# A change to a kernel

A Trainium2 kernel in raw Bass. Each change is traced through the code before it is run; then its result is given, and at the end why.

## The inputs

From the reference program:

~~~python
kernel_name = 'mk_decoder_postln_d2_seqx_r4_89a94b'
~~~

The reference program's inputs, by name, type and shape:

~~~text
x: float32 [8, 256, 512]
ctx_2048: float32 [8, 256, 512]
L0_attn_w_qkv: float32 [1536, 512]
L0_attn_w_out: float32 [512, 512]
L0_xattn_Wq: float32 [512, 512]
L0_xattn_bq: float32 [512]
L0_xattn_Wkv: float32 [512, 1024]
L0_xattn_bkv: float32 [1024]
L0_xattn_Wp: float32 [512, 512]
L0_xattn_bp: float32 [512]
L0_ffn_W0: float32 [2048, 512]
L0_ffn_bias0: float32 [2048]
L0_ffn_W1: float32 [512, 2048]
L0_ffn_bias1: float32 [512]
L1_attn_W_in: float32 [512, 1024]
L1_attn_conv_w: float32 [512, 512, 4]
L1_attn_conv_b: float32 [512]
L1_attn_W_x: float32 [512, 160]
L1_attn_W_dt: float32 [128, 512]
L1_attn_b_dt: float32 [512]
L1_attn_A_log: float32 [512, 16]
L1_attn_D: float32 [512]
L1_attn_W_out: float32 [512, 512]
L1_xattn_Wq: float32 [512, 512]
L1_xattn_Wg: float32 [512, 512]
L1_xattn_bg: float32 [512]
L1_xattn_Wkv: float32 [1024, 512]
L1_xattn_Wo: float32 [512, 512]
L1_ffn_gate: float32 [8, 512]
L1_ffn_expert_bias: float32 [8]
L1_ffn_w1: float32 [8, 256, 512]
L1_ffn_w2: float32 [8, 512, 256]
L1_ffn_w3: float32 [8, 256, 512]
L1_ffn_shared_w1: float32 [256, 512]
L1_ffn_shared_w2: float32 [512, 256]
L1_ffn_shared_w3: float32 [256, 512]
~~~

## The kernel

This version passes the check below. Parts that the changes do not touch are left out, as marked.

~~~python
from contextlib import ExitStack
import concourse.bass as bass
from concourse import mybir
F32 = mybir.dt.float32
F16 = mybir.dt.float16
BF16 = mybir.dt.bfloat16
I16 = mybir.dt.int16
ALU = mybir.AluOpType
ACT = mybir.ActivationFunctionType
AX = mybir.AxisListType
P = 128
B, S, D = 8, 256, 512
T = B * S
TT = T // P
TB = S // P
KD = D // P
H, HD = 16, 32
HQ = P // HD
EPS = 1e-5
SCALE = 1.0 / float(HD) ** 0.5
# ... lines 21 to 23 left out
ONE = 1
class Chain:
    def __init__(self, eng, sem, per=0, turn=0):
        self.eng, self.sem, self.per, self.turn, self.n = eng, sem, per, turn, 0
    def __call__(self, ins):
        self.n += 1
        ins.then_inc(self.sem, 1)
        self.eng.wait_ge(self.sem, ONE + self.turn * self.per + self.n)
    def end(self):
        assert self.n == self.per, (self.n, self.per)
def normalise(v, chain, y, out, ln, n):
    for t in range(TB):
        ins = v.bn_stats(ln.stats[:, t, :], y[:, t, :])
    chain(ins)
    v.sem_inc(ln.stats_seen, 1)
    for t in range(TB):
        ins = v.bn_aggr(ln.moments[:, t, :], ln.stats[:, t, :])
    chain(ins)
    v.tensor_scalar(ln.shifted[:, :], ln.moments[:, :, 1], EPS, None, ALU.add).then_inc(ln.shifted_ready, 1)
    v.wait_ge(ln.rstd_ready, ONE + n + 1)
    for t in range(TB):
        ins = v.tensor_scalar(out[:, t, :], y[:, t, :], ln.moments[:, t, 0:1], ln.rstd[:, t:t + 1],
                              ALU.subtract, ALU.mult)
# ... lines 47 to 50 left out
class Norm:
    def __init__(self, p):
        self.stats = p.sb("stats", [P, TB, 6])
        self.moments = p.sb("moments", [P, TB, 2])
        self.shifted = p.sb("shifted", [P, TB])
        self.rstd = p.sb("rstd", [P, TB])
        self.minus_half = p.sb("minus_half", [P, TB])
        self.stats_seen = p.sem("stats_seen")
        self.half_set = p.sem("half_set")
        self.shifted_ready = p.sem("shifted_ready")
        self.rstd_ready = p.sem("rstd_ready")
# ... lines 62 to 65 left out
def each(col, n):
    return col.rearrange("p (h o) -> p h o", o=1).to_broadcast([P, col.shape[-1], n])
# ... lines 68 to 72 left out
def to_features(pe, dst, w, at, xT, tiles=KD):
# ... lines 74 to 78 left out
def to_tokens(pe, dst, xT, w, at=0, width=D, tiles=KD, first=True, last=True):
# ... lines 80 to 91 left out
def stream(sp, load, store, first_loaded=False):
# ... lines 93 to 102 left out
class Phase:
    def __init__(self, nc, name):
        self.nc, self.name, self.stack, self.sems = nc, name, ExitStack(), []
# ... lines 106 to 109 left out
    def clear(self):
        self.nc.all_engine_barrier()
        nums = sorted(s.num for s in self.sems)
# ... lines 113 to 119 left out
    def sb(self, name, shape, dt=F32):
        return self.stack.enter_context(self.nc.sbuf_tensor(f"{self.name}_{name}", shape, dt))
    def ps(self, name, shape, dt=F32):
        return self.stack.enter_context(self.nc.psum_tensor(f"{self.name}_{name}", shape, dt))
    def sem(self, name, start=ONE):
        self.sems.append(self.stack.enter_context(self.nc.semaphore(f"{self.name}_{name}")))
        if start:
            self.nc.gpsimd.sem_inc(self.sems[-1], start)
        return self.sems[-1]
# ... lines 129 to 137 left out
def self_attention(nc, A, x_in, x_out):
    with Phase(nc, "sa") as p:
# ... lines 140 to 149 left out
        prob = [p.sb(f"prob{s}", [P, HQ, 3, P]) for s in (0, 1)]
        probT = [p.sb(f"probT{s}", [P, HQ, P]) for s in range(3)]
        top = p.sb("top", [P, HQ, 2])
        neg = [p.sb(f"neg{s}", [P, HQ, 2]) for s in (0, 1)]
        total = [p.sb(f"total{s}", [P, HQ, 2]) for s in (0, 1)]
        inv = p.sb("inv", [P, HQ, 2])
# ... lines 156 to 160 left out
        wide = p.ps("wide", [P, TB, D])
        sc = p.ps("sc", [P, 3, D])
        tp = p.ps("tp", [P, HQ, P])
# ... lines 164 to 175 left out
        block = p.block()
        def steps(eng, step, after_first=False):
# ... lines 178 to 188 left out
        def _(sp):
            sp.dma_start(ident[:, :], A["ident"]).then_inc(consts, 16)
            sp.dma_start(x[:, :, :], tokens(x_in, 0)).then_inc(x_loaded, 16)
            sp.dma_start(w_qkv[:, :, :], tiled(A["w_qkvT"])).then_inc(w_loaded, 16)
            sp.dma_start(mask[:, :, :], A["window_mask"]).then_inc(consts, 16)
            sp.dma_start(w_out[:, :, :], tiled(A["w_outT"])).then_inc(wo_loaded, 16)
            def step(n, s, has_y, back, has_a):
                if has_y:
                    sp.wait_ge(y_done, ONE + n - 1)
                    sp.dma_start(y[:, :, :], tokens(x_in, n - 1)).then_inc(res_loaded, 16)
                if has_a and not (isinstance(n, int) and n + 2 >= B):
                    sp.wait_ge(xT_ps, ONE + n + 2)
                    sp.dma_start(x[:, :, :], tokens(x_in, n + 2)).then_inc(x_loaded, 16)
                if has_y:
                    sp.wait_ge(y_done, ONE + n)
                    sp.dma_start(tokens(x_out, n - 1), y_out[:, :, :]).then_inc(stored, 16)
            steps(sp, step)
            sp.wait_ge(stored, ONE + 16 * B)
        @block.gpsimd
        def _(g):
            inverse_roots(g, ln)
        @block.tensor
        def _(pe):
            def scores(n, s, r):
# ... lines 213 to 223 left out
            def step(n, s, has_y, back, has_a):
                def values(r, between):
                    between(0)
                    pe.wait_ge(normed, ONE + n * HQ + r + 1)
                    for part in range(3):
                        pe.wait_ge(tp_sb, ONE + (n * HQ + r) * 3 + part)
# ... lines 230 to 244 left out
                def output(i):
                    if not has_y:
                        return
                    t, first = i // 2, i % 2 == 0
# ... lines 249 to 256 left out
                def turn_input():
# ... lines 258 to 262 left out
                    transpose_tokens(pe, as_features(wide), x, ident).then_inc(xT_ps, 1)
# ... lines 264 to 314 left out
        def _(act):
            def exps(n, s, r):
                act.wait_ge(neg_ready, ONE + n * HQ + r + 1)
                if not (isinstance(n, int) and n * HQ + r < 2):
                    act.wait_ge(tp_ps, ONE + (n * HQ + r - 1) * 3)
                for j in range(HQ):
                    act.activation(prob[r % 2][:, j, 0, :], masked[r % 2][:, j, 0, :], ACT.Exp, scale=SCALE,
                                   bias=neg[r % 2][:, j, 0:1], accum_out=total[r % 2][:, j, 0:1])
                    ins = act.activation(prob[r % 2][:, j, 1:3, :].rearrange("p a b -> p (a b)"),
                                         masked[r % 2][:, j, 1:3, :].rearrange("p a b -> p (a b)"), ACT.Exp,
                                         scale=SCALE, bias=neg[r % 2][:, j, 1:2],
                                         accum_out=total[r % 2][:, j, 1:2])
                ins.then_inc(prob_ready, 1)
            def step(n, s, has_y, back, has_a):
                copy = lambda dst, src: act.activation(flat(dst[:, :, :]), flat(src[:, :, :]), ACT.Copy)
                for r in range(HQ):
                    ahead(n, s, r + 1, back, has_a, exps) if back else None
                    if r == 0 and has_a:
                        act.wait_ge(xT_ps, ONE + n + 2)
                        copy(xT, wide).then_inc(xT_sb, 1)
                    if r == 1 and has_a:
                        act.wait_ge(q_ps, ONE + n + 2)
                        copy(q[1 - s], wide).then_inc(q_sb, 1)
                    if r == 2 and has_a:
                        act.wait_ge(k_ps, ONE + n + 2)
                        copy(k[1 - s], wide).then_inc(k_sb, 1)
                    if r == 3 and has_a:
                        act.wait_ge(v_ps, ONE + n + 2)
                        copy(val[1 - s], wide).then_inc(v_sb, 1)
                if back:
                    act.wait_ge(oT_ps, ONE + (n + 1) * HQ)
                    act.wait_ge(y_ps, ONE + n)
                    copy(oT, oT_psum).then_inc(oT_sb, 1)
# ... lines 348 to 351 left out
        def _(v):
            v.wait_ge(consts, ONE + 32)
            def soften(n, s, r):
# ... lines 355 to 364 left out
                v.sem_inc(sc_read, 1)
# ... lines 366 to 370 left out
            def divide(n, s, r):
# ... lines 372 to 375 left out
                v.tensor_tensor(prob[r % 2][:, :, 1:3, :].rearrange("p j a c -> p j (a c)"),
                                prob[r % 2][:, :, 1:3, :].rearrange("p j a c -> p j (a c)"),
                                inv[:, :, 1:2].to_broadcast([P, HQ, S]), ALU.mult).then_inc(normed, 1)
            def copies(n, s, r):
                for part in range(3):
                    v.wait_ge(tp_ps, ONE + (n * HQ + r) * 3 + part + 1)
                    v.wait_ge(oT_ps, ONE + n * HQ + r)
                    v.tensor_copy(probT[part][:, :, :], tp[:, :, :]).then_inc(tp_sb, 1)
            def step(n, s, has_y, back, has_a):
                last = Chain(v, chain_y, 3, n - 1)
                for r in range(HQ):
# ... lines 387 to 390 left out
                    if r == 0 and has_y:
# ... lines 392 to 394 left out
                        v.sem_inc(y_read, 1)
# ... lines 396 to 408 left out
def quantise_rows(v, chain, ps, bias, raw, peak, scale, inverse, factor):
    heads = lambda a: a.rearrange("p t (h d) -> p (t h) d", d=HD)
# ... lines 411 to 419 left out
def cross_projections(nc, A, x_in, keep):
    MOVES = 1 + TB * H // 8
    with Phase(nc, "xp") as p:
# ... lines 423 to 432 left out
        scale = [p.sb(f"scale{i}", [P, TB * H]) for i in (0, 1)]
        inverse = p.sb("inverse", [P, TB * H])
        q_int = p.sb("q_int", [P, TB, D], BF16)
        qT = p.sb("qT", [P, KD, S], BF16)
        kT = p.sb("kT", [3 * HD, H, S], BF16)
# ... lines 438 to 445 left out
        wide = [p.ps(f"wide{s}", [P, TB, D]) for s in range(3)]
        vt_ps = [p.ps(f"vt_ps{s}", [P, TB, D], BF16) for s in (0, 1)]
# ... lines 448 to 455 left out
        q_int_ready = p.sem("q_int_ready"); moved = p.sem("moved"); move_read = p.sem("move_read"); kept = p.sem("kept"); sp_waited = p.sem("sp_waited")
        v_int_ready = p.sem("v_int_ready"); vt_ready = p.sem("vt_ready"); vt_read = p.sem("vt_read")
        chain_v = p.sem("chain_v"); chain_g = p.sem("chain_g"); waited = p.sem("waited"); tail = p.sem("tail")
        block = p.block()
# ... lines 460 to 468 left out
        def _(sp):
# ... lines 470 to 476 left out
            def load(pair, s):
                n = pair * 2 + s
                sp.wait_ge(xT_ps, ONE + pair * 2)
                sp.dma_start(x[s][:, :, :], tokens(x_in, n)).then_inc(x_loaded[s], 16)
                sp.wait_ge(v_ps, ONE + pair * 2)
                sp.dma_start(cT[s][:, :, :], tiled(A["ctxT"])[:, :, bass.ds(n * S, S)]).then_inc(c_loaded[s], 16)
            def keep_q_k(pair, s):
                n = pair * 2 + s
                sp.wait_ge(move_read, ONE + (n + 1) * MOVES)
                sp.sem_inc(sp_waited, 1)
                sp.dma_start(tiled(keep.qT)[:, :, bass.ds(n * S, S)], qT[:, :, :]).then_inc(kept, 16)
                sp.dma_start(keep.kT.rearrange("h r t -> r h t")[:, :, bass.ds(n * S, S)], kT[:, :, :]).then_inc(kept, 16)
# ... lines 489 to 491 left out
        def _(pe):
            pe.wait_ge(consts, ONE + 64)
            def move(n, s):
                for u in range(MOVES):
# ... lines 496 to 498 left out
                    if u == 0:
                        pe.wait_ge(q_int_ready, ONE + n + 1)
                        pe.wait_ge(keep.ident_b_ready, ONE + 1)
                        ins = transpose_tokens(pe, as_features(bank), q_int, keep.ident_b)
                    else:
                        if u == 1:
                            pe.wait_ge(k_split_ready, ONE + n + 1)
                        t, first = (u - 1) // 2, (u - 1) % 2 * 8
# ... lines 507 to 511 left out
            def step(n, s, has_move):
# ... lines 513 to 537 left out
                for m in range(KD):
                    for c in range(KD):
                        ins = pe.matmul(wide[0][:, :, :].rearrange("p t (a s) -> p (t a) s", s=S)[:, m, :],
# ... lines 541 to 544 left out
            move(B - 1, 1)
            pe.wait_ge(move_read, ONE + B * MOVES)
            pe.wait_ge(v_int_ready, ONE + 1)
            for i in range(TT // TB):
                if i >= 2:
                    pe.wait_ge(vt_read, ONE + i - 1)
                for t in range(TB):
                    for m in range(KD):
                        at = (i * TB + t) * P
                        ins = pe.transpose(vt_ps[i % 2][:, t, m * P:(m + 1) * P], vT_int[:, m, at:at + P],
                                           keep.ident_b[:, :])
                ins.then_inc(vt_ready, 1)
        @block.scalar
        def _(act):
            act.wait_ge(consts, ONE + 64)
            act.activation(keep.ident_b[:, :], keep.ident[:, :], ACT.Copy).then_inc(keep.ident_b_ready, 1)
            def move_out(n, s):
                act.wait_ge(kept, ONE + n * 32)
                for u in range(MOVES):
                    act.wait_ge(moved, ONE + n * MOVES + u + 1)
                    bank = vt_ps[(n_banks(s) + u) % 2]
                    if u == 0:
                        ins = act.activation(flat(qT[:, :, :]), flat(bank[:, :, :]), ACT.Copy)
                    else:
                        t, first = (u - 1) // 2, (u - 1) % 2 * 8
                        ins = act.activation(kT[:, first:first + 8, t * P:(t + 1) * P],
                                             flat(bank[:, :, :])[0:3 * HD, :].rearrange("p (h c) -> p h c", c=P), ACT.Copy)
                    ins.then_inc(move_read, 1)
            def step(n, s, has_move):
                act.wait_ge(xT_ps, ONE + n + 1)
                act.wait_ge(q_ps, ONE + n)
                act.activation(flat(xT[:, :, :]), flat(wide[0][:, :, :]), ACT.Copy).then_inc(xT_sb, 1)
                if has_move:
                    move_out(n - 1, 1 - s)
            steps(act, step)
            move_out(B - 1, 1)
# ... lines 581 to 587 stand in the diff
            v.wait_ge(consts, ONE + 64)
            with v.Fori(0, B // 2) as pair:
                for s in (0, 1):
                    n = pair * 2 + s
                    chain = Chain(v, chain_v, 5 + 6 + 1, n)
                    v.wait_ge(k_ps, ONE + n + 1)
                    v.wait_ge(k_int_ready, ONE + n)
                    v.wait_ge(k_split_ready, ONE + n)
                    quantise_rows(v, chain, wide[2], b_k[:, :], raw, peak, scale[0], inverse, 1.0)
                    v.sem_inc(k_raw, 1)
                    v.tensor_scalar(k_int[:, :, :], raw[:, :, :], ROUND, ROUND, ALU.add, ALU.subtract)\
                        .then_inc(k_int_ready, 1)
                    v.wait_ge(k_int_ready, ONE + n + 1)
                    v.wait_ge(q_ps, ONE + n + 1)
                    quantise_rows(v, chain, wide[1], b_q[:, :], raw, peak, scale[1], inverse, SCALE)
                    v.sem_inc(q_raw, 1)
                    v.wait_ge(moved, ONE + n * MOVES)
                    v.tensor_scalar(q_int[:, :, :], raw[:, :, :], ROUND, ROUND, ALU.add, ALU.subtract)\
                        .then_inc(q_int_ready, 1)
                    chain(v.tensor_scalar(keep.q_scale[:, bass.ds(n * TB, TB), :],
                                          scale[1][:, :].rearrange("p (t h) -> p t h", h=H), 1.0, None, ALU.mult))
                    v.wait_ge(v_ps, ONE + n + 1)
                    for m in range(KD):
                        ins = v.tensor_scalar(vT[:, m:m + 1, bass.ds(n * S, S)],
                                              wide[0][:, :, :].rearrange("p t (a s) -> p (t a) s", s=S)[:, m:m + 1, :],
                                              b_v[:, m:m + 1], None, ALU.add)
                    ins.then_inc(v_sb, 1)
                    v.wait_ge(v_sb, ONE + n + 1)
                    chain.end()
            end = Chain(v, tail)
            end(v.tensor_reduce(v_peak[:, :], vT[:, :, :], AX.X, ALU.max, apply_absolute_value=True))
            end(v.tensor_scalar(keep.v_scale[:, :], v_peak[:, :], 1.0 / 127.0, 1e-8, ALU.mult, ALU.max))
            end(v.reciprocal(v_inv[:, :], keep.v_scale[:, :]))
            for m in range(KD):
                ins = v.tensor_scalar(vT[:, m, :], vT[:, m, :], v_inv[:, m:m + 1], ROUND, ALU.mult, ALU.add)
            end(ins)
            v.tensor_scalar(vT_int[:, :, :], vT[:, :, :], ROUND, None, ALU.subtract).then_inc(v_int_ready, 1)
        @block.gpsimd
        def _(g):
            with g.Fori(0, B // 2) as pair:
                for s in (0, 1):
                    n = pair * 2 + s
                    chain = Chain(g, chain_g, 5, n)
                    part = lambda i: k_split[s][:, :, :, i, :].rearrange("p t h d -> p (t h) d")
                    heads = lambda a: a[:, :, :].rearrange("p t (h d) -> p (t h) d", d=HD)
                    g.wait_ge(k_int_ready, ONE + n + 1)
                    chain(g.tensor_tensor(heads(k_val), heads(k_int), scale[0][:, :].rearrange("p (h o) -> p h o", o=1)
                                          .to_broadcast([P, TB * H, HD]), ALU.mult))
                    g.wait_ge(moved, ONE + pair * 2 * MOVES)
                    g.sem_inc(waited, 1)
                    chain(g.tensor_scalar(part(0), heads(k_val), 1.0, None, ALU.mult))
                    chain(g.tensor_tensor(heads(k_rest), heads(k_val), part(0), ALU.subtract))
                    g.sem_inc(waited, 1)
                    chain(g.tensor_scalar(part(1), heads(k_rest), 1.0, None, ALU.mult))
# ... lines 642 to 700 stand in the diff
                for a in range(3):
                    rows = slice(a * HD, (a + 1) * HD)
                    sp.dma_start(qT[s][rows, :], keep.qT.rearrange("(h r) t -> h r t", r=HD)[bass.ds(h, 1), :, :]
# ... lines 704 to 855 stand in the diff
                g.tensor_copy(scale[s][:, :], keep.q_scale[:, :, bass.ds(h, 1)].rearrange("p t o -> p (t o)"))
                g.tensor_copy(v_head[s][:, :, :], keep.v_int[:, :, bass.ds(h * HD, HD)]).then_inc(v_ready, 1)
            def body(h, s):
                g.wait_ge(tile_done, ONE + h * TT)
                g.sem_inc(waited, 1)
                stage_v(h + 1, (s + 1) % SLOTS)
            stage_v(0, 0)
            body(0, 0)
            body(1, 1)
            body(2, 2)
            with g.Fori(1, (H - 1) // SLOTS) as turn:
                for j in range(SLOTS):
                    body(turn * SLOTS + j, j)
def cross_output(nc, A, x_in, x_out, keep):
    with Phase(nc, "xo") as p:
        w = p.sb("w", [P, KD, D])
        b = p.sb("b", [P, D])
        x = [p.sb(f"x{s}", [P, TB, D]) for s in (0, 1)]
        o = [p.sb(f"o{s}", [P, TB, D]) for s in (0, 1)]
        xb = p.sb("xb", [P, TB, D])
        oT = p.sb("oT", [P, KD, S])
        y = p.sb("y", [P, TB, D])
        y_out = [p.sb(f"y_out{s}", [P, TB, D]) for s in (0, 1)]
        ln = Norm(p)
        oT_psum = [p.ps(f"oT_psum{s}", [P, KD, S]) for s in (0, 1)]
        y_psum = [p.ps(f"y_psum{s}", [P, TB, D]) for s in (0, 1)]
        w_loaded = p.sem("w_loaded")
        x_loaded = [p.sem(f"x_loaded{s}") for s in (0, 1)]
        o_loaded = [p.sem(f"o_loaded{s}") for s in (0, 1)]
        stored = [p.sem(f"stored{s}") for s in (0, 1)]
        oT_ps = p.sem("oT_ps"); oT_sb = p.sem("oT_sb"); y_ps = p.sem("y_ps"); y_read = p.sem("y_read")
        xb_ready = p.sem("xb_ready"); y_done = p.sem("y_done"); chain_v = p.sem("chain_v")
        block = p.block()
        @block.sync
        def _(sp):
            sp.dma_start(w[:, :, :], tiled(A["L0_xattn_Wp"])).then_inc(w_loaded, 16)
            sp.dma_start(b[:, :], over_partitions(A["L0_xattn_bp"], D)).then_inc(w_loaded, 16)
            def load(pair, s):
                n = pair * 2 + s
                sp.wait_ge(oT_ps, ONE + pair * 2)
                sp.dma_start(o[s][:, :, :].rearrange("p t d -> p (t d)"),
                             keep.o[:, bass.ds(n * TB, TB), :].rearrange("p t d -> p (t d)")).then_inc(o_loaded[s], 16)
                sp.wait_ge(xb_ready, ONE + pair * 2)
                sp.dma_start(x[s][:, :, :], tokens(x_in, n)).then_inc(x_loaded[s], 16)
            def store(pair, s):
                sp.wait_ge(y_done, ONE + pair * 2 + s + 1)
                sp.dma_start(tokens(x_out, pair * 2 + s), y_out[s][:, :, :]).then_inc(stored[s], 16)
            stream(sp, load, store)
            for s in (0, 1):
                sp.wait_ge(stored[s], ONE + 16 * (B // 2))
        @block.gpsimd
        def _(g):
            g.memset(ln.minus_half[:, :], -0.5).then_inc(ln.half_set, 1)
            g.wait_ge(ln.half_set, ONE + 1)
            g.wait_ge(w_loaded, ONE + 32)
            with g.Fori(0, B // 2) as pair:
                for s in (0, 1):
                    n = pair * 2 + s
                    g.wait_ge(x_loaded[s], ONE + pair * 16 + 16)
                    g.wait_ge(y_read, ONE + n)
                    g.tensor_tensor(xb[:, :, :], x[s][:, :, :],
                                    b[:, :].rearrange("p (o d) -> p o d", o=1).to_broadcast([P, TB, D]), ALU.add)\
                        .then_inc(xb_ready, 1)
                    inverse_root(g, ln, n)
# ... lines 920 to 942 left out
        def _(act):
            with act.Fori(0, B // 2) as pair:
                for s in (0, 1):
                    n = pair * 2 + s
                    act.wait_ge(oT_ps, ONE + n + 1)
                    act.wait_ge(y_ps, ONE + n)
                    for m in range(KD):
                        ins = act.activation(oT[:, m, :], oT_psum[s][:, m, :], ACT.Copy, scale=keep.v_scale[:, m:m + 1])
                    ins.then_inc(oT_sb, 1)
        @block.vector
        def _(v):
            with v.Fori(0, B // 2) as pair:
                for s in (0, 1):
                    n = pair * 2 + s
                    chain = Chain(v, chain_v, 3, n)
                    v.wait_ge(y_done, ONE + n)
                    v.wait_ge(y_ps, ONE + n + 1)
                    v.wait_ge(xb_ready, ONE + n + 1)
                    chain(v.tensor_tensor(y[:, :, :], y_psum[s][:, :, :], xb[:, :, :], ALU.add))
                    v.sem_inc(y_read, 1)
                    v.wait_ge(stored[s], ONE + pair * 16)
                    normalise(v, chain, y, y_out[s], ln, n).then_inc(y_done, 1)
                    chain.end()
def cross_attention(nc, A, x_in, x_out):
    with Phase(nc, "xa") as keep:
        keep.ident = keep.sb("ident", [P, P])
        keep.ident_b = keep.sb("ident_b", [P, P], BF16)
        keep.qT = nc.dram_tensor("xa_qT", [D, T], BF16, kind="Internal").ap()
        keep.kT = nc.dram_tensor("xa_kT", [H, 3 * HD, T], BF16, kind="Internal").ap()
        keep.v_int = keep.sb("v_int", [P, TT, D], BF16)
        keep.q_scale = keep.sb("q_scale", [P, TT, H])
        keep.v_scale = keep.sb("v_scale", [P, KD])
        keep.ident_b_ready = keep.sem("ident_b_ready")
        cross_projections(nc, A, x_in, keep)
        keep.o = keep.sb("o", [P, TT, D])
        cross_heads(nc, keep)
        cross_output(nc, A, x_in, x_out, keep)
def gelu_ffn(nc, A, x_in, x_out):
# ... lines 981 to 983 left out
    with Phase(nc, "gf") as p:
# ... lines 985 to 1011 left out
        block = p.block()
        chunks = [(w0, A["W0T"], c) for c in range(KD)] + [(w1, A["W1T"], c) for c in range(KD)]
        def part(w, c, i):
# ... lines 1015 to 1022 left out
        def _(sp):
# ... lines 1024 to 1034 left out
            def load(pair, s):
                sp.wait_ge(x_free[s], ONE + pair)
                sp.dma_start(x[s][:, :, :], tokens(x_in, pair * 2 + s)).then_inc(x_loaded[s], 16)
# ... lines 1038 to 1044 left out
        def _(g):
            for i, (w, _, c) in enumerate(chunks):
                g.wait_ge(rest_ready, ONE + i + 1)
                g.tensor_scalar(part(w, c, 1), rest[i % 2][:, :], 1.0, None, ALU.mult).then_inc(mid_ready, 1)
            inverse_roots(g, ln)
# ... lines 1050 to 1085 left out
        def _(act):
            def top(i):
                w, _, c = chunks[i]
                act.wait_ge(w_loaded[i % 2], ONE + 16 * (i // 2) + 16)
                act.activation(part(w, c, 0), whole[i % 2][:, :], ACT.Copy).then_inc(top_ready, 1)
            def turned(n):
                act.wait_ge(xT_ps, ONE + n + 1)
                act.wait_ge(hid_ps, ONE + n * HALVES)
                act.activation(flat(xT[:, :, :]), flat(xT_psum[:, :, :]), ACT.Copy).then_inc(xT_sb, 1)
            def step(n, s, more):
                act.wait_ge(y_ps, ONE + n - s)
                for m in range(KF):
                    if m % 2 == 0:
                        act.wait_ge(hid_ps, ONE + n * HALVES + m // 2 + 1)
                    ins = act.activation(hid[s][:, m, :], hid_psum[m // 2 % 3][:, m % 2, :], ACT.Gelu,
                                         bias=b0[:, m:m + 1])
# ... lines 1102 to 1110 left out
        def _(v):
            def remainder(i):
# ... lines 1113 to 1116 left out
                v.tensor_tensor(rest[i % 2][:, :], whole[i % 2][:, :], part(w, c, 0), ALU.subtract).then_inc(rest_ready, 1)
            remainder(0)
            for i, (w, _, c) in enumerate(chunks):
# ... lines 1120 to 1123 left out
                v.tensor_tensor(part(w, c, 2), rest[i % 2][:, :], part(w, c, 1), ALU.subtract).then_inc(split, 1)
            with v.Fori(0, B // 2) as pair:
                for s in (0, 1):
# ... lines 1127 to 1130 left out
                    v.sem_inc(y_read, 1)
                    chain(v.tensor_tensor(y[:, :, :], x[s][:, :, :], e[:, :, :], ALU.add))
                    v.sem_inc(x_free[s], 1)
# ... lines 1134 to 1136 left out
def state_space(nc, A, x_in, x_out):
    N = 16
# ... lines 1139 to 1141 left out
    HALF = N // 2
    CHUNKS = 2 * KD
    with Phase(nc, "ss") as p:
# ... lines 1145 to 1171 left out
        part = [p.sb(f"part{s}", [P, 2, S]) for s in (0, 1)]
        total = p.sb("total", [P, S])
# ... lines 1174 to 1194 left out
        block = p.block()
# ... lines 1196 to 1207 left out
        def _(sp):
# ... lines 1209 to 1219 left out
            def step(n, s, has_y, back, has_a, has_b):
# ... lines 1221 to 1233 left out
                if has_a:
                    sp.wait_ge(bc_out, ONE + 16 * (n + 2))
                    sp.wait_ge(drive_ready, ONE + (n + 1) * CHUNKS)
                    sp.dma_start(flat(b_all[:, :, :]), slot[:, 0:N * S].to_broadcast([P, N * S])).then_inc(b_in, 16)
                    sp.wait_ge(weighted, ONE + (n + 1) * CHUNKS)
                    sp.dma_start(flat(c_all[:, :, :]), slot[:, N * S:2 * N * S].to_broadcast([P, N * S])).then_inc(c_in, 16)
# ... lines 1240 to 1301 left out
        def _(act):
            act.wait_ge(consts, ONE + 80)
            act.activation(flat(a[:, :, :]), flat(a[:, :, :]), ACT.Exp).then_inc(a_ready, 1)
            act.wait_ge(a_ready, ONE + 2)
            act.wait_ge(padded, ONE + 1)
            def step(n, s, has_y, back, has_a, has_b):
                def decays(k):
                    if not (isinstance(n, int) and n * CHUNKS + k < 2):
                        act.wait_ge(scanned, ONE + n * CHUNKS + k - 1)
                    for i in range(HALF):
                        ins = act.activation(decay[k % 2][:, i, 1:], delta[:, k // 2, 1:], ACT.Exp,
                                             scale=a[:, k // 2, (k % 2) * HALF + i:(k % 2) * HALF + i + 1])
# ... lines 1314 to 1318 left out
                if has_b:
                    act.wait_ge(xT_ps, ONE + n + 3)
                    act.wait_ge(gate_ps, ONE + n + 1)
                    act.activation(flat(xT[s][:, :, :]), flat(w1[:, :, :]), ACT.Copy).then_inc(xT_sb, 1)
                if back:
                    decays(2)
                if has_b:
                    act.wait_ge(xc_ps, ONE + n + 3)
                    act.wait_ge(conv_ps, ONE + n + 2)
                    act.activation(xc[:, :, PAD:], as_features(w1), ACT.Copy).then_inc(xc_sb, 1)
# ... lines 1329 to 1338 left out
                if has_a:
# ... lines 1340 to 1342 left out
                    act.activation(bc[:, :], small[0:2 * N, 1, :], ACT.Copy).then_inc(dbc_sb, 1)
# ... lines 1344 to 1351 left out
                if has_a:
                    act.wait_ge(abs_ready, ONE + n + 2)
                    act.activation(flat(soft[:, :, :]), flat(soft[:, :, :]), ACT.Exp, scale=-1.0).then_inc(exp_z, 1)
                    act.wait_ge(exp_z, ONE + n + 2)
                    act.activation(flat(soft[:, :, :]), flat(soft[:, :, :]), ACT.Ln, bias=1.0).then_inc(soft_ready, 1)
                if back:
                    act.wait_ge(y_ps, ONE + n)
                    act.activation(flat(xs_held[:, :, :]), flat(xs[s][:, :, :]), ACT.Copy).then_inc(held, 1)
            steps(act, step)
        @block.gpsimd
        def _(g):
            g.memset(ln.minus_half[:, :], -0.5).then_inc(ln.half_set, 1)
            g.wait_ge(ln.half_set, ONE + 1)
            def post(n, s, m):
# ... lines 1366 to 1370 left out
                g.tensor_tensor(total[:, :], part[m % 2][:, 0, :], part[m % 2][:, 1, :], ALU.add).then_inc(added, 1)
                g.tensor_scalar(skipped[:, :], u[s][:, m, :], skip[:, m:m + 1], None, ALU.mult).then_inc(added, 1)
                g.wait_ge(added, ONE + (n * KD + m) * 3 + 2)
                g.tensor_tensor(total[:, :], total[:, :], skipped[:, :], ALU.add).then_inc(added, 1)
                g.wait_ge(added, ONE + (n * KD + m) * 3 + 3)
                g.tensor_tensor(out[:, m, :], total[:, :], gate[s][:, m, :], ALU.mult).then_inc(m_done, 1)
            def step(n, s, has_y, back, has_a, has_b):
                def drive(k):
                    if not (isinstance(n, int) and n * CHUNKS + k < 2):
                        g.wait_ge(summed, ONE + n * CHUNKS + k - 1)
                    g.tensor_tensor(state[k % 2][:, :, :], spread(du[:, k // 2, :], HALF),
                                    b_all[:, (k % 2) * HALF:(k % 2 + 1) * HALF, :], ALU.mult).then_inc(drive_ready, 1)
# ... lines 1383 to 1404 left out
        def _(v):
# ... lines 1406 to 1411 left out
            v.tensor_scalar(flat(a[:, :, :]), flat(a[:, :, :]), -1.0, None, ALU.mult).then_inc(a_ready, 1)
            def step(n, s, has_y, back, has_a, has_b):
# ... lines 1414 to 1420 left out
                def chunk(k):
                    m, half = k // 2, k % 2
# ... lines 1423 to 1475 left out
def linear_attention(nc, A, x_in, x_out):
    SMALL = 1e-6
    with Phase(nc, "la") as p:
# ... lines 1479 to 1518 left out
        block = p.block()
# ... lines 1520 to 1527 left out
        def _(sp):
            sp.dma_start(ident[:, :], A["ident"]).then_inc(consts, 16)
            sp.dma_start(blocks[:, :], A["blocks"]).then_inc(consts, 16)
            sp.dma_start(block_sums[:, :], A["block_sums"]).then_inc(consts, 16)
            sp.dma_start(b_g[:, :], over_partitions(A["L1_xattn_bg"], D)).then_inc(consts, 16)
            sp.dma_start(w_kv[:, :, :], tiled(A["wkvT"])).then_inc(kv_loaded, 16)
            for tile, name in ((w_q, "wqT"), (w_g, "wgT"), (w_o, "woT")):
                sp.dma_start(tile[:, :, :], tiled(A[name])).then_inc(w_loaded, 16)
            def load(pair, s):
                n = pair * 2 + s
                sp.wait_ge(v_ps, ONE + pair * 2)
                sp.dma_start(cT[s][:, :, :], tiled(A["ctxT"])[:, :, bass.ds(n * S, S)]).then_inc(c_loaded[s], 16)
                sp.wait_ge(x_free[s], ONE + pair)
                sp.dma_start(x[s][:, :, :], tokens(x_in, n)).then_inc(x_loaded[s], 16)
            def store(pair, s):
                sp.wait_ge(y_done, ONE + pair * 2 + s + 1)
                sp.dma_start(tokens(x_out, pair * 2 + s), y_out[s][:, :, :]).then_inc(stored[s], 16)
            stream(sp, load, store)
            for s in (0, 1):
                sp.wait_ge(stored[s], ONE + 16 * (B // 2))
        @block.gpsimd
        def _(gp):
            inverse_roots(gp, ln)
# ... lines 1551 to 1667 left out
def experts(nc, A, x_in, x_out):
    E = 8
    HID = 256
    KH = HID // P
    with Phase(nc, "ex") as p:
# ... lines 1673 to 1679 left out
        bias = p.sb("bias", [P, E])
        order = p.sb("order", [P, E])
        ident = p.sb("ident", [P, P])
        ident_b = p.sb("ident_b", [P, P], BF16)
        x = [p.sb(f"x{s}", [P, TB, D]) for s in (0, 1)]
        xT = p.sb("xT", [P, KD, S])
        score = p.sb("score", [P, TB, E])
# ... lines 1687 to 1704 left out
        tp = [p.ps(f"tp{i}", [P, KD, S], BF16) for i in (0, 1)]
# ... lines 1706 to 1713 left out
        block = p.block()
# ... lines 1715 to 1722 left out
        def _(sp):
            sp.dma_start(ident[:, :], A["ident"]).then_inc(consts, 16)
            sp.dma_start(order[:, :], A["order"]).then_inc(consts, 16)
            sp.dma_start(bias[:, :], over_partitions(A["L1_ffn_expert_bias"], E)).then_inc(consts, 16)
            sp.dma_start(router[:, :, :], tiled(A["routerT"])).then_inc(consts, 16)
            for tile, name in ((s1, "s1T"), (s3, "s3T"), (s2, "s2T")):
                sp.dma_start(tile[:, :, :], tiled(A[name])).then_inc(s_loaded, 16)
            def load(pair, s):
                sp.wait_ge(x_free[s], ONE + pair)
                sp.dma_start(x[s][:, :, :], tokens(x_in, pair * 2 + s)).then_inc(x_loaded[s], 16)
            def store(pair, s):
                sp.wait_ge(y_done, ONE + pair * 2 + s + 1)
                sp.dma_start(tokens(x_out, pair * 2 + s), y_out[s][:, :, :]).then_inc(stored[s], 16)
            stream(sp, load, store)
            for s in (0, 1):
                sp.wait_ge(stored[s], ONE + 16 * (B // 2))
        @block.gpsimd
        def _(g):
            for tile, name in ((w1, "w1T"), (w3, "w3T"), (w2, "w2T")):
                g.dma_start(tile[:, :, :], tiled(A[name])).then_inc(e_loaded, 16)
            inverse_roots(g, ln)
            g.wait_ge(e_loaded, 48)
        @block.tensor
        def _(pe):
# ... lines 1747 to 1762 left out
            def step(n, s, more):
# ... lines 1764 to 1766 left out
                def turn(e):
# ... lines 1768 to 1903 left out
def layouts(i):
# ... lines 1905 to 1908 left out
    keep = np.stack([late, early, late], 1)
    return {
# ... lines 1911 to 1927 left out
        "order": np.tile(np.arange(8, 0, -1, dtype=np.float32), (P, 1)),
# ... lines 1929 to 1943 left out
~~~

## The check

Each version is built for the chip and then run in the instruction-level simulator with its race detector on. The run must end, and the outputs must be finite and agree with the reference within bounds. A version can fail by a data race, a semaphore race, a deadlock, NaN or inf, wrong values, a read of memory that it has not written, or a refusal by the build. The simulator fills memory that was never written with NaN and refuses most reads of bytes that still belong to an earlier tile. The race detector takes semaphore waits and drains, with what follows from them, as order. Queue order serves between TensorE's matmuls and transposes, except in the row-tile case below; on another engine it does not order a compute instruction's write after an earlier compute instruction's read, whatever the distance. It also counts as data races, when nothing orders them, two engines on one PSUM bank and 32-partition quadrant, reads included; two matmuls from different row tiles of one tiling mode into one bank and quadrant; and two Pool instructions in which different Q7 cores both read or both write the same 16 partitions, the cores being counted from each operand's start partition. A wait on an engine's compute instruction covers its earlier compute instructions. Most reads of SBUF or PSUM bytes last written under another tensor's name are refused, padding included.

## Change 1, to the kernel above

~~~diff
--- before.py
+++ after.py
@@ -581,7 +581,8 @@
             for i in range(TT // TB):
                 act.wait_ge(vt_ready, ONE + i + 1)
                 act.activation(keep.v_int[:, i * TB:(i + 1) * TB, :].rearrange("p t d -> p (t d)"),
-                               vt_ps[i % 2][:, :, :].rearrange("p t d -> p (t d)"), ACT.Copy).then_inc(vt_read, 1)
+                               vt_ps[i % 2][:, :, :].rearrange("p t d -> p (t d)"), ACT.Copy, scale=WHOLE)\
+                    .then_inc(vt_read, 1)
             act.wait_ge(vt_read, ONE + TT // TB)
         @block.vector
         def _(v):
@@ -642,59 +643,45 @@
                     chain(g.tensor_tensor(part(2), heads(k_rest), part(1), ALU.subtract))
                     g.sem_inc(k_split_ready, 1)
                     chain.end()
-KEYS = 1024
 SLOTS = 3
-GROUP = 8
-GROUPS = TT // GROUP
-USES = TT * GROUPS
-class Transposes:
-    def __init__(self):
-        self.order = []
-        for t in range(TT):
-            self.order += [(t, 0), (t, 1)]
-        self.by = {}
-        for u, (t, g) in enumerate(self.order):
-            self.by[u] = "a" if g == 1 else "v"
-        self.count = {e: sum(x == e for x in self.by.values()) for e in "av"}
-    def use(self, t, g):
-        return self.order.index((t, g))
-    def copied(self, eng, sems, h, u):
-        e = self.by[u % USES]
-        eng.wait_ge(sems[e], ONE + h * self.count[e] + sum(self.by[i] == e for i in range(u + 1)))
+RING = 4
+LAG = 3
+WIDE = 1536
+NARROW = T - WIDE
+WHOLE = 2.0 ** 24
 def cross_heads(nc, keep):
-    tr = Transposes()
     with Phase(nc, "xh") as p:
         qT = [p.sb(f"qT{s}", [3 * HD, T], BF16) for s in range(SLOTS)]
         kT = [p.sb(f"kT{s}", [3 * HD, T], BF16) for s in range(SLOTS)]
         v_head = [p.sb(f"v_head{s}", [P, TT, HD], BF16) for s in range(SLOTS)]
         scale = [p.sb(f"scale{s}", [P, TT]) for s in range(SLOTS)]
         minus = [p.sb(f"minus{s}", [P, TT]) for s in range(SLOTS)]
-        prob = [p.sb(f"prob{s}", [P, 2 * KEYS], I16) for s in (0, 1)]
-        probT = [p.sb(f"probT{s}", [P, TT, P], BF16) for s in (0, 1)]
-        top = p.sb("top", [P, 3])
+        prob = [p.sb(f"prob{s}", [P, T], I16) for s in range(RING)]
+        probT = [p.sb(f"probT{s}", [P, TT, P], I16) for s in range(RING)]
+        top = p.sb("top", [P, 2])
         low = p.sb("low", [P, 1])
         bias = [p.sb(f"bias{s}", [P, 1]) for s in (0, 1)]
         total = [p.sb(f"total{s}", [P, 2, TT]) for s in range(SLOTS)]
-        both = p.sb("both", [P, TT])
-        inv = p.sb("inv", [P, TT])
-        sc = [p.ps(f"sc{i}", [P, KEYS]) for i in range(SLOTS)]
-        tp = p.ps("tp", [P, GROUP * P], BF16)
+        both = p.sb("both", [P, TT // 2])
+        inv = p.sb("inv", [P, TT // 2])
+        wide = [p.ps(f"wide{i}", [P, WIDE]) for i in (0, 1)]
+        narrow = p.ps("narrow", [P, NARROW])
         o = p.ps("o", [P, TT, HD])
-        scores_ready = p.sem("scores_ready"); bias_ready = p.sem("bias_ready"); exp_done = p.sem("exp_done")
-        tp_ready = p.sem("tp_ready")
-        copied = {"a": p.sem("copied_by_scalar"), "v": p.sem("copied_by_vector")}
+        wide_ready = p.sem("wide_ready"); narrow_ready = p.sem("narrow_ready")
+        bias_ready = p.sem("bias_ready"); exp_done = p.sem("exp_done")
+        turned = [p.sem(f"turned{s}") for s in range(RING)]
         tile_done = p.sem("tile_done"); o_read = p.sem("o_read")
         chain_v = p.sem("chain_v"); chain_o = p.sem("chain_o")
         waited = p.sem("waited"); v_ready = p.sem("v_ready")
         loaded = [p.sem(f"loaded{s}") for s in range(SLOTS)]; sp_waited = p.sem("sp_waited")
         block = p.block()
+        LAPS = TT // RING
+        HALF = TT // 2
         def heads(eng, body):
             body(0, 0)
             with eng.Fori(0, (H - 1) // SLOTS) as turn:
                 for j in range(1, SLOTS + 1):
                     body(turn * SLOTS + j, j % SLOTS)
-        def row(s, i):
-            return sc[(2 * TT * s + i) % SLOTS]
         @block.sync
         def _(sp):
             def load(h, s):
@@ -704,152 +691,109 @@
                                  .rearrange("h r t -> (h r) t")).then_inc(loaded[s], 16)
                     sp.dma_start(kT[s][rows, :], keep.kT[bass.ds(h, 1), rows, :].rearrange("h r t -> (h r) t"))\
                         .then_inc(loaded[s], 16)
-            def following(h, s):
-                sp.wait_ge(tile_done, ONE + h * TT)
-                sp.sem_inc(sp_waited, 1)
-                load(h + 1, (s + 1) % SLOTS)
+            def body(h, s, following, first=False):
+                for t in range(TT):
+                    sp.wait_ge(exp_done, ONE + h * 2 * TT + 2 * t + 2)
+                    if t >= RING or not first:
+                        sp.wait_ge(tile_done, ONE + h * TT + t - RING + 1)
+                    sp.sem_inc(sp_waited, 1)
+                    sp.dma_start_transpose(probT[t % RING][:, :, :], prob[t % RING][:, :]).then_inc(turned[t % RING], 16)
+                    if t == LAG:
+                        load(following, (s + 1) % SLOTS)
             load(0, 0)
-            for h in range(SLOTS):
-                following(h, h)
-            with sp.Fori(1, (H - 1) // SLOTS) as turn:
-                for j in range(SLOTS):
-                    following(turn * SLOTS + j, j)
-            sp.wait_ge(tile_done, ONE + (H - 1) * TT)
-            load(0, H % SLOTS)
+            body(0, 0, 1, True)
+            with sp.Fori(0, (H - 1) // SLOTS - 1) as turn:
+                for j in range(1, SLOTS + 1):
+                    body(turn * SLOTS + j, j % SLOTS, turn * SLOTS + j + 1)
+            for h in range(H - SLOTS, H):
+                body(h, h % SLOTS, (h + 1) % H)
             for s in range(SLOTS):
                 sp.wait_ge(loaded[s], ONE + 96 * len(range(s, H + 1, SLOTS)))
         @block.tensor
         def _(pe):
-            def score(s, i):
-                t, half = i // 2, i % 2
-                for c in range(2):
-                    at = half * KEYS + c * D
-                    pe.matmul(row(s, i)[:, c * D:(c + 1) * D], qT[s][:, t * P:(t + 1) * P],
-                              kT[s][:, at:at + D], start=True, stop=True).then_inc(scores_ready, 1)
-            def move(h, t, g):
-                tr.copied(pe, copied, h, tr.use(t, g) - 1)
-                for j in range(GROUP):
-                    b = g * GROUP + j
-                    ins = pe.transpose(tp[:, j * P:(j + 1) * P], prob[t % 2][:, b * P:(b + 1) * P].bitcast(BF16),
-                                       keep.ident_b[:, :])
-                ins.then_inc(tp_ready, 1)
-            def values(h, s, t, g):
-                tr.copied(pe, copied, h, tr.use(t, g))
-                for j in range(GROUP):
-                    b = g * GROUP + j
-                    ins = pe.matmul(o[:, t, :], probT[t % 2][:, b, :], v_head[s][:, b, :],
+            def score(s, t, out, at):
+                for c in range(out.shape[-1] // D):
+                    ins = pe.matmul(out[:, c * D:(c + 1) * D], qT[s][:, t * P:(t + 1) * P],
+                                    kT[s][:, at + c * D:at + (c + 1) * D], start=True, stop=True)
+                return ins
+            def score_wide(s, t):
+                score(s, t, wide[t % 2], 0).then_inc(wide_ready, 1)
+            def score_narrow(s, t):
+                score(s, t, narrow, WIDE).then_inc(narrow_ready, 1)
+            def values(h, s, t):
+                pe.wait_ge(turned[t % RING], ONE + 16 * (h * LAPS + t // RING + 1))
+                if t % HALF == 0:
+                    pe.wait_ge(o_read, ONE + 2 * h + t // HALF - 1) if not (isinstance(h, int) and h == 0) else None
+                for b in range(TT):
+                    ins = pe.matmul(o[:, t, :], probT[t % RING][:, b, :].bitcast(F16), v_head[s][:, b, :],
                                     start=(b == 0), stop=(b == TT - 1))
-                if g == GROUPS - 1:
-                    ins.then_inc(tile_done, 1)
+                ins.then_inc(tile_done, 1)
+            def body(h, s):
+                up = (s + 1) % SLOTS
+                for t in range(TT):
+                    pe.wait_ge(exp_done, ONE + h * 2 * TT + 2 * t + 1)
+                    score_narrow(s, t + 1) if t + 1 < TT else score_narrow(up, 0)
+                    if t >= LAG:
+                        values(h, s, t - LAG)
+                    elif not isinstance(h, int):
+                        values(h - 1, (s - 1) % SLOTS, TT + t - LAG)
+                    pe.wait_ge(exp_done, ONE + h * 2 * TT + 2 * t + 2)
+                    if t + 2 == TT:
+                        pe.wait_ge(loaded[up], ONE + (h + 1 - up) * 32 + 96)
+                    score_wide(s, t + 2) if t + 2 < TT else score_wide(up, t + 2 - TT)
+            pe.wait_ge(loaded[0], ONE + 96)
+            score_wide(0, 0)
+            score_narrow(0, 0)
+            score_wide(0, 1)
+            heads(pe, body)
+            for t in range(TT - LAG, TT):
+                values(H - 1, (H - 1) % SLOTS, t)
+        @block.scalar
+        def _(act):
             def body(h, s):
                 first = isinstance(h, int)
                 for t in range(TT):
-                    for half in range(2):
-                        i = 2 * t + half
-                        pe.wait_ge(exp_done, ONE + h * 2 * TT + i + 1)
-                        if i + SLOTS < 2 * TT:
-                            score(s, i + SLOTS)
-                        else:
-                            if i + SLOTS == 2 * TT:
-                                up = (s + 1) % SLOTS
-                                pe.wait_ge(loaded[up], ONE + (h + 1 - up) * 32 + 96)
-                            score((s + 1) % SLOTS, i + SLOTS - 2 * TT)
-                        past = (h, s, t - 1) if t > 0 else (h - 1, (s - 1) % SLOTS, TT - 1)
-                        if half == 0 and t == 2:
-                            pe.wait_ge(o_read, ONE + h)
-                            values(h, s, 0, 0)
-                            values(h, s, 0, 1)
-                        if half == 0 and t != 1 and not (first and t == 0):
-                            values(*past, 0)
-                        move(h, t, half)
-                        if half == 0 and t != 1 and not (first and t == 0):
-                            values(*past, 1)
-            pe.wait_ge(keep.ident_b_ready, ONE + 1)
-            pe.wait_ge(loaded[0], ONE + 96)
-            for i in range(SLOTS):
-                score(0, i)
-            heads(pe, body)
-            for g in range(GROUPS):
-                values(H - 1, (H - 1) % SLOTS, TT - 1, g)
-        def copy_out(eng, tr_out, s, h, t, g):
-            u = tr.use(t, g)
-            eng.wait_ge(tp_ready, ONE + h * USES + u + 1)
-            if t >= 2:
-                eng.wait_ge(tile_done, ONE + h * TT + t - 1)
-            else:
-                eng.wait_ge(tile_done, ONE + h * TT)
-            tr_out(probT[t % 2][:, g * GROUP:(g + 1) * GROUP, :].rearrange("p b q -> p (b q)"),
-                   tp[:, :].bitcast(I16)).then_inc(copied[tr.by[u]], 1)
-        @block.scalar
-        def _(act):
-            copy = lambda out, src: act.activation(out, src, ACT.Copy)
-            def exps(h, s, t, half):
-                act.activation(prob[t % 2][:, half * KEYS:(half + 1) * KEYS], row(s, 2 * t + half)[:, :],
-                               ACT.Exp, bias=bias[t % 2][:, :], scale=scale[s][:, t:t + 1],
-                               accum_out=total[s][:, half, t:t + 1]).then_inc(exp_done, 1)
-            def body(h, s):
-                for t in range(TT):
                     act.wait_ge(bias_ready, ONE + h * TT + t + 1)
-                    exps(h, s, t, 0)
-                    if t > 0:
-                        copy_out(act, copy, s, h, t - 1, 1)
-                    elif not isinstance(h, int):
-                        copy_out(act, copy, (s - 1) % SLOTS, h - 1, TT - 1, 1)
-                    exps(h, s, t, 1)
+                    if t >= RING or not first:
+                        act.wait_ge(turned[t % RING], ONE + 16 * (h * LAPS + t // RING))
+                    act.activation(prob[t % RING][:, WIDE:], narrow[:, :], ACT.Exp, bias=bias[t % 2][:, :],
+                                   scale=scale[s][:, t:t + 1], accum_out=total[s][:, 1, t:t + 1]).then_inc(exp_done, 1)
+                    act.activation(prob[t % RING][:, 0:WIDE], wide[t % 2][:, :], ACT.Exp, bias=bias[t % 2][:, :],
+                                   scale=scale[s][:, t:t + 1], accum_out=total[s][:, 0, t:t + 1]).then_inc(exp_done, 1)
             act.preload_act_table_set("exp_and_others")
             heads(act, body)
-            copy_out(act, copy, (H - 1) % SLOTS, H - 1, TT - 1, 1)
         @block.vector
         def _(v):
-            copy = lambda out, src: v.tensor_copy(out, src)
-            def invert(h, s):
-                chain = Chain(v, chain_o, 2, h)
-                v.wait_ge(exp_done, ONE + (h + 1) * 2 * TT)
-                chain(v.tensor_tensor(both[:, :], total[s][:, 0, :], total[s][:, 1, :], ALU.add))
+            def finish(h, s, part):
+                chain = Chain(v, chain_o, 4, h)
+                chain.n = 2 * part
+                tiles = slice(part * HALF, (part + 1) * HALF)
+                v.wait_ge(exp_done, ONE + h * 2 * TT + (part + 1) * TT)
+                chain(v.tensor_tensor(both[:, :], total[s][:, 0, tiles], total[s][:, 1, tiles], ALU.add))
                 chain(v.reciprocal(inv[:, :], both[:, :]))
-                chain.end()
-            def finish(h):
-                v.wait_ge(tile_done, ONE + (h + 1) * TT)
-                v.tensor_tensor(keep.o[:, :, bass.ds(h * HD, HD)], o[:, :, :],
-                                inv[:, :].rearrange("p (t o) -> p t o", o=1).to_broadcast([P, TT, HD]), ALU.mult)\
+                v.wait_ge(tile_done, ONE + h * TT + (part + 1) * HALF)
+                v.tensor_tensor(keep.o[:, tiles, bass.ds(h * HD, HD)], o[:, tiles, :], each(inv[:, :], HD), ALU.mult)\
                     .then_inc(o_read, 1)
-            def maximum(h, s, i):
-                scores = row(s, i % (2 * TT))
-                if i % 2 == 0:
-                    v.wait_ge(scores_ready, ONE + h * 4 * TT + 2 * i + 2)
-                    return v.tensor_reduce(top[:, 0:1], scores[:, :], AX.X, ALU.max)
-                for c in range(2):
-                    v.wait_ge(scores_ready, ONE + h * 4 * TT + 2 * i + c + 1)
-                    ins = v.tensor_reduce(top[:, 1 + c:2 + c], scores[:, c * D:(c + 1) * D], AX.X, ALU.max)
-                return ins
             def body(h, s):
                 first = isinstance(h, int)
                 chain = Chain(v, chain_v, TT * 2 + 1, h)
                 v.wait_ge(v_ready, ONE + h + 1)
                 chain(v.tensor_scalar(minus[s][:, :], scale[s][:, :], -1.0, None, ALU.mult))
                 for t in range(TT):
-                    chain(maximum(h, s, 2 * t + 1))
+                    v.wait_ge(wide_ready, ONE + h * TT + t + 1)
+                    v.tensor_reduce(top[:, 0:1], wide[t % 2][:, :], AX.X, ALU.max)
+                    v.wait_ge(narrow_ready, ONE + h * TT + t + 1)
+                    chain(v.tensor_reduce(top[:, 1:2], narrow[:, :], AX.X, ALU.max))
                     chain(v.tensor_reduce(low[:, :], top[:, :], AX.X, ALU.max))
                     v.tensor_scalar(bias[t % 2][:, :], low[:, :], minus[s][:, t:t + 1], LN255,
                                     ALU.mult, ALU.add).then_inc(bias_ready, 1)
-                    if t > 0:
-                        copy_out(v, copy, s, h, t - 1, 0)
-                    elif not first:
-                        copy_out(v, copy, (s - 1) % SLOTS, h - 1, TT - 1, 0)
-                    if t + 1 < TT:
-                        maximum(h, s, 2 * t + 2)
-                    else:
-                        maximum(h, (s + 1) % SLOTS, 2 * TT)
-                    if t == 0 and not first:
-                        invert(h - 1, (s - 1) % SLOTS)
-                    if t == 1 and not first:
-                        finish(h - 1)
+                    if t == 4 and not first:
+                        finish(h - 1, (s - 1) % SLOTS, 1)
+                    if t == 12:
+                        finish(h, s, 0)
                 chain.end()
-            maximum(0, 0, 0)
             heads(v, body)
-            copy_out(v, copy, (H - 1) % SLOTS, H - 1, TT - 1, 0)
-            invert(H - 1, (H - 1) % SLOTS)
-            finish(H - 1)
+            finish(H - 1, (H - 1) % SLOTS, 1)
         @block.gpsimd
         def _(g):
             def stage_v(h, s):
~~~

### Trace

1. Hunks in order.
- Hunk 1: the copy `vt_ps` → `keep.v_int` gains `scale=WHOLE` (2^24). `vt_read` is unchanged.
- Hunk 2: `Transposes` goes. `prob` [P,2048] I16 and `probT` [P,16,128] I16 become rings of 4. `top` is [P,2], `both`/`inv` are [P,8]. PSUM holds `wide[0..1]` [P,1536], `narrow` [P,512] and `o` [P,16,32]. New semaphores are `wide_ready`, `narrow_ready` and `turned[0..3]`.
- Hunk 3, sync: one `dma_start_transpose` per tile, and the next head's load at t=3.
- Hunk 3, tensor: new score split, `values` lags 3 tiles, reads `probT` as F16, and has a new `o_read` wait.
- Hunk 3, scalar: two Exps per tile, copies removed.
- Hunk 3, vector: `finish` in two halves, at t=12 and at t=4 of the next head.

2. Scale. `WHOLE` is a module name, bound before any phase function is called. `v_int` holds small integers, and times 2^24 they are exact in BF16. An I16 value n of at most 255, read as F16, is the subnormal n·2^-24, so the product is n·v as before. The Trainium skill does not say whether TensorE keeps F16 subnormals or takes an F16 with a BF16 operand. This remains open.

3. PSUM space. Each `wide` is 6144 B (3 banks), `narrow` is 2048 B, and `o` is 16·32·4 = 2048 B. The total is 6144·2+2048+2048 = 16384 B, exactly 8 banks. All 16 tiles of `o` lie in one bank, across all 128 partitions. Each score matmul writes 512 columns, one bank.

4. Transposing DMA. The destination is SBUF, the queue is SP, there are 128 partitions and one transposing stream. The Trainium skill's page "DMA: Bandwidth & Descriptors" lists 2-byte types and names bf16 and fp16. I16 is 2 bytes but not named. A refusal is possible, but the printed lines do not decide it.

5. Rings.
- SP tile t waits `exp_done >= ONE+32h+2t+2`, which is both Exps of tile t.
- For t=4, h=0 it waits `tile_done >= ONE+1`, so `values` of tile 0 has read `probT[0]`. For h=1, t=0 it waits ONE+13, tile 12 of head 0, the last user of slot 0.
- Scalar at t=4 waits `turned[0] >= ONE+16`, the transpose that read `prob[0]`.
- `values(0,0,4)` waits ONE+32, the second transpose on that slot.
- Can two DMAs fill one `turned` count? The next one waits on `tile_done`, which follows TensorE's wait for the full 16, so only one is in flight.
- Is there a cycle? Transpose t needs tile t−4, issued at PE step t−1, which needs only transpose t−4. The chain runs backwards and ends.

6. Loads. SP covers h=0, then 1..12 in `Fori(0,4)`, then 13..15. The load at t=3 follows `tile_done >= ONE+16h`, so head h−1 is complete and the target slot was last used by head h−2. At h=15, up=1, PE waits (16−1)·32+96 = 576, six loads. Slot 1 gets heads 1, 4, 7, 10, 13 and the wrap load, six in all, which matches the count.

7. Score banks.
- `score_narrow(t+1)` follows `exp_done >= ...+2t+1`, the narrow Exp of t, which follows `bias_ready` t and so VectorE's reduce of `narrow`.
- `score_wide(t+2)` follows `...+2t+2`, the wide Exp of t.
- VectorE at t+1 reads `wide[(t+1)%2]` while ScalarE reads `wide[t%2]`, which are different banks.
- VectorE reads `narrow` only after `narrow_ready`, which is behind ScalarE's read.
All three engines are kept apart here.

8. Small vector tiles.
- `top` at t+1 is written after the chained reduce into `low`.
- `low` at t+1 is written after the chained narrow reduce, a wait that covers the earlier `tensor_scalar` reading `low`.
- `bias[t%2]` at t+2 follows `narrow_ready`, issued after the narrow Exp of t+1, which covers both Exps of t.
- `chain_o` counts 4h+1, 4h+2 for part 0 and 4h+3, 4h+4 for part 1, in issue order.
- `inv` is rewritten after a chained add that comes later than the previous multiply.
- `total[s]` is read after `exp_done >= ONE+32h+16(part+1)`, and every column read is written by then.

9. Bank `o`, head 0. `o_read` reaches ONE+2h+1 after `finish(h,·,0)` and ONE+2h+2 after part 1. VectorE at t=12 increments `bias_ready` (count 13) and then runs `finish(0,0,0)`: `v.wait_ge(tile_done, ONE + 8)` and a read of `o[:, 0:8, :]`. Is TensorE off the bank during that read?
- PE step 11 waits `exp_done >= ONE+23`, issues `score_narrow(0,12)` and then `values(0,0,8)`, writing `o[:, 8, :]`. The `o_read` wait is skipped because h is the int 0.
- VectorE's waits on TensorE before the read are `wide_ready` 13, `narrow_ready` 13 and `tile_done` 8. All are incremented by instructions issued before `values(0,0,8)`, so the read does not follow that write.
- In the other direction, `values(0,0,8)` depends on `bias_ready` 12 and on `turned[0]` for tile 8, both earlier than `finish`.
- PE step 12 waits `exp_done >= ONE+25`, behind `bias_ready` 13, also issued before `finish`. It then writes `o[:, 9, :]`.
- Only step 13, behind `bias_ready` 14, is ordered after the read.
The bytes are disjoint: tiles 0..7 fill 0–1023, tiles 8 and 9 fill 1024–1279. The Trainium skill's page "PSUM — Partial Sum Buffer" states that different addresses in one bank and quadrant still collide, and the check counts two engines on one bank and quadrant as a data race. The matmuls of tiles 8 and 9 are unordered with VectorE's read.

10. Later heads. `values(1,·,0)` waits `o_read >= ONE+1`, only part 0 of head 0. `finish(0,0,1)` reads `o[:, 8:16, :]` at VectorE t=4 of head 1. PE step 3 writes tile 0 after `score_narrow(4)`, and step 4 writes tile 1 behind the bias issued before that `finish`. This is the same bank conflict. `values(h,·,8)` waits ONE+2h, not ONE+2h+1. The waits guard bytes per half, whereas the removed `pe.wait_ge(o_read, ONE + h)` guarded the whole bank.

11. Remaining places. `stage_v` for head h+1 follows `tile_done >= ONE+16h`, so the lagged `values(h−1, 13..15)` are complete, and the slot written last belonged to h−2. `finish` part 1 needs tile 15 of the previous head, issued at PE step 2 before VectorE t=4 can pass `narrow_ready`, so no deadlock forms. Groups in `o` run one after another, each opening with `start=True`, and finished tiles keep their data.

12. Weighing. Rings, loads, score banks and chains close. The I16 transpose and the F16 with BF16 matmul could be refused at build, which would come first, but no printed line shows a refusal. The subnormal question would surface only at the final comparison. The missing order on bank `o` holds on every schedule, first in head 0 between `values(0,0,8)` or `values(0,0,9)` and `finish(0,0,0)`. The forecast is a data race, a PSUM bank conflict between TensorE and VectorE.

Verdict before the run: it fails with a data race (chance of passing: 4 in 100).

### Result

The version failed with a data race.

~~~text
PsumBankConflict: PSUM bank conflict (core 0): DVE READ(xh_o) and the earlier PE WRITE(xh_o) both use PSUM bank 7, partitions 0-31, and nothing orders them: the earlier instruction is PE instruction #2372 and engine DVE is only synchronized with PE instructions through #2356.
Prior Instruction I-5065 :  PE Matmult out=[dt.float32@xh_o_set+256:[[512, 128], [1, 32]]] in=[dt.bfloat16@xh_v_head0_set+480:[[512, 128], [1, 32]], dt.float16@xh_probT0_set+1920:[[2048, 128], [1, 128]]] start_tensor_calc=False stop_tensor_calc=True tile_size=(128, 128) tile_position=(0, 0)  update:S[xh_tile_done]++1
Current Instruction I-7205 : DVE TensorTensor wait:S[xh_tile_done]>=9 out=[dt.float32@xa_o_set:[[8192, 128], [512, 8], [1, 32]]] in=[dt.float32@xh_o_set:[[512, 128], [1, 256]], dt.float32@xh_inv_set:[[8, 128], [1, 8], [0, 32]]] op=AluOpType.mult  update:S[xh_o_read]++1
~~~

## Trying a fix

Steps 9 and 10 found it. PE #2372, writing `xh_o`+256 from `probT0`, is the last matmul of `values(0,0,8)`; DVE's I-7205 is `finish(0,0,0)`, synchronized only through #2356. Both places need bank-wide waits: no free bank remains for splitting `o`.

~~~diff
--- before.py
+++ after.py
@@ -724,5 +724,5 @@
                 pe.wait_ge(turned[t % RING], ONE + 16 * (h * LAPS + t // RING + 1))
                 if t % HALF == 0:
-                    pe.wait_ge(o_read, ONE + 2 * h + t // HALF - 1) if not (isinstance(h, int) and h == 0) else None
+                    pe.wait_ge(o_read, ONE + 2 * h + t // HALF)
                 for b in range(TT):
                     ins = pe.matmul(o[:, t, :], probT[t % RING][:, b, :].bitcast(F16), v_head[s][:, b, :],
~~~

Each half now starts only after every earlier read of bank `o`, while `tile_done` already puts each read after the earlier writes. The new waits risk a deadlock, but `score_narrow` for tiles 12 and 4 is issued before `values` of tiles 8 and 0, so VectorE can reach `finish`. At head 0, tile 0 the wait is met by the starting count. Wrong values from the transpose layout or subnormals remain a smaller risk. Chance of passing: 85 in 100.

The patched version passed the check.

The run confirms that the waits order bank `o` in both directions, for the reported pair and for step 10's later heads, and that no deadlock or wrong value follows in the simulator; the patched version was not run on a chip. It cures the fault and keeps both `finish` halves. It gives up the overlap of the matmuls of tiles 8 and 9, or of tiles 0 and 1, with a `finish` read. The printed lines show no further place to mend.

## Why change 1 failed

The deciding rule comes from the check and from the Trainium skill's "PSUM — Partial Sum Buffer": two engines on one bank and quadrant collide even at different addresses.

Before the change, `finish` waited `tile_done >= ONE + (h + 1) * TT` and TensorE waited `o_read >= ONE + h` before tile 0, so the whole bank changed hands once a head.

A chip would be harmed when the accesses overlap in time: that page reports `PSUM_COLLISION`, status 1004 and wrong read data.

The trace in hindsight. Step 9 decided it and named the reported pair, `values(0,0,8)` against `finish(0,0,0)`.

Step 5 is false in "needs only transpose t−4": step t−1 also waits on `exp_done`, whose Exp waits on transpose t−5, and tiles 0 and 8 wait on `o_read` after head 0. These waits also point backwards.

Step 2's "at most 255" rested on `LN255`, whose value is not printed.

The build accepted the I16 transpose and the F16 with BF16 matmul. The patched version keeps both and `WHOLE`, and its pass settles subnormals for the simulator only. Step 10's second conflict, in later heads, was not reported in the failing run; the same patched line orders it.

To carry over. When a change lets two engines use PSUM with no wait between them, as when one reads part of a tile while matmuls still fill another part, work out the bank and quadrants of both accesses. If they share a bank and quadrant, waits must order the two accesses, whichever comes first, even when the bytes are disjoint or both only read.
